# A change to a kernel

A Trainium2 kernel in Tile for eight cores. Each change is traced through the code before it is run; then its result is given, and at the end why.

## The kernel

This version passes the check below. Lines that stand in the diff are not repeated here, as marked.

~~~python
import concourse.bass as bass
from concourse import mybir
BF = mybir.dt.bfloat16
F32 = mybir.dt.float32
AF = mybir.ActivationFunctionType
ALU = mybir.AluOpType
N = 3327
F = 256
L = 416
NK = 26
DUP = 7 * L
GROUPS = [(0, 256), (256, 160)]
TILES = {0: [0, 1], 1: [2, 3, 4]}
TCOL = [(0, 128), (128, 128), (256, 128), (384, 16), (400, 16)]
EPS = 1e-5
K2 = 32
def input_shard_spec():
    return {}
def kernel(tc, ins, outs):
    nc = tc.nc
    out = outs[0]
    ins = {k: v[tuple(slice(None) for _ in v.shape)] for k, v in ins.items()}
    pid = nc.sync.partition_id()
    row0 = nc.s_assert_within(pid * L - (pid + 1) // 8, 0, N - L, skip_runtime_bounds_check_because="the core index is below 8")
# ... lines 25 to 32 stand in the diff
        nc.vector.memset(xn[:, 3, :], 0.0)
        nc.sync.dma_start(out=xn[:, 0:3, :], in_=ins["x"][bass.ds(row0, 384), :].rearrange("(t p) f -> p t f", p=128))
        nc.sync.dma_start(out=xn[0:32, 3, :], in_=ins["x"][bass.ds(row0 + 384, 32), :])
        def load_w(name, eng):
# ... lines 37 to 45 stand in the diff
        def load_adj(s0, s1, c0):
            n = s1 - s0
# ... lines 48 to 85 stand in the diff
                                fill=1.0, base=0, channel_multiplier=1)
        ident = cp.tile([128, 128], BF, name="ident")
        nc.vector.tensor_copy(ident[:], identf[:])
        Cm = cp.tile([128, 2, F], BF, name="Cm")
        nc.vector.memset(Cm[:], -1.0 / F)
        for h in range(2):
            nc.vector.tensor_scalar(Cm[:, h, h * 128:(h + 1) * 128], identf[:], 1.0, -1.0 / F, ALU.mult, ALU.add)
        ones = cp.tile([128, 128], BF, name="ones")
        nc.vector.memset(ones[:], 1.0)
        onef = cp.tile([1, 1], F32, name="onef")
        nc.vector.memset(onef[:], 1.0)
        avg = cp.tile([128, 1], BF, name="avg")
# ... lines 98 to 107 stand in the diff
        xr = cp.tile([128, 2, L], BF, name="xr")
        yb = cp.tile([128, 2, L], BF, name="yb")
        hT = cp.tile([128, 2, L], BF, name="hT")
        ra = cp.tile([128, 2, L], F32, name="ra")
        rb = cp.tile([128, 2, L], F32, name="rb")
        tt = cp.tile([128, 2, L], F32, name="tt")
        rstd = cp.tile([128, 5], F32, name="rstd")
        dinv = cp.tile([128, 5], F32, name="dinv")
        invdeg_b = cp.tile([128, L], F32, name="invdeg_b")
# ... lines 117 to 129 stand in the diff
                return lambda g: nat[0:(128 if g < 3 else 32), g, r * L + t * 128:r * L + t * 128 + 128]
            tp = kt - 24
            return lambda g: natr[0:(128 if g < 3 else 32), g, tp, :]
        order = [t * 8 + r for r in range(8) for t in range(3)] + [24, 25]
        def transpose_adj(kts):
            for a in range(0, len(kts), 2):
                pair = kts[a:a + 2]
                p = ps([128, 2, 512], BF)
                for b, kt in enumerate(pair):
                    src = cols_of(kt)
                    for g in range(4):
# ... lines 141 to 157 stand in the diff
                s = TCOL[t][0]
                for fi in range(2):
                    mm(v[:, t:t + 1], sq[:, fi, s:s + 128], avg[:], fi == 0, fi == 1)
            a, b = ts[0], ts[-1] + 1
            sd = wp.tile([128, 5], F32, name="sd")
            nc.scalar.activation(sd[:, a:b], v[:, a:b], AF.Sqrt, bias=epst[:])
            nc.vector.reciprocal(rstd[:, a:b], sd[:, a:b])
        def bcast(g, col, dst):
            c0, n = GROUPS[g]
            p = ps([128, 256])
            for t in TILES[g]:
                s, w = TCOL[t]
                mm(p[:, s - c0:s - c0 + w], col[0:w, t:t + 1].to_broadcast([w, 128]), identf[0:w, 0:w], True, True)
            nc.vector.tensor_copy(dst, p[:, 0:n])
        with tc.collective(replica_groups=[list(range(8))],
                           shared_outs=[t[:] for e in evs for t in e], sems=28) as cc:
            nsem = [0]
            def exchange(l, t, src):
# ... lines 176 to 216 stand in the diff
            for t in range(4):
                w = 128 if t < 3 else 32
                for h in range(2):
                    nc.tensor.transpose(p[:, h, t * 128:t * 128 + w], xn[0:w, t, h * 128:(h + 1) * 128], ident[0:w, 0:w])
            nc.vector.tensor_copy(yb[:], p[:, :, 0:L])
            nc.scalar.activation(xr[:], p[:, :, 0:L], AF.Copy)
            p = ps([128, 4, F], BF)
            for c in range(4):
                for h in range(2):
                    nc.tensor.transpose(p[:, c, h * 128:(h + 1) * 128], lW[:, h, c * 128:(c + 1) * 128], ident[:])
            nc.vector.tensor_copy(lT[:], p[:])
            p = ps([128, 2, F])
            for co in range(2):
# ... lines 230 to 258 stand in the diff
            nc.vector.reciprocal(degc[:], degc[:])
            nc.vector.reciprocal(dinv[:], scol[:])
            nc.scalar.activation(dinv[:], dinv[:], AF.Sqrt)
            for g in range(2):
                c0, n = GROUPS[g]
                bcast(g, degc, invdeg_b[:, c0:c0 + n])
                bcast(g, dinv, dinv_b[:, c0:c0 + n])
            rstd_b = cp.tile([128, L], F32, name="rstd_b")
# ... lines 267 to 402 stand in the diff
                    p = ps([128, F], BF)
                    for h in range(2):
# ... lines 405 to 440 stand in the diff
                    for fi in range(2):
                        mm(p[0:w, :], yb[:, fi, s:s + w], Cm[:, fi, :], fi == 0, fi == 1)
                    ss = wp.tile([128, 1], F32, name="ss")
                    junk = wp.tile([128, F], F32, name="junk")
                    nc.scalar.activation(junk[0:w, :], p[0:w, :], AF.Square, accum_out=ss[0:w, :])
                    nc.scalar.activation(ss[0:w, :], ss[0:w, :], AF.Sqrt, bias=epst[0:w, :], scale=1.0 / F)
# ... lines 447 to 465 stand in the diff
~~~

## The check

Each version is built for the chip and then run in the instruction-level simulator with its race detector on. The run must end, and the outputs must be finite and agree with the reference within bounds. A version can fail by a data race, a semaphore race, a deadlock, NaN or inf, wrong values, a read of memory that it has not written, or a refusal by the build. The simulator fills memory that was never written with NaN and refuses most reads of bytes that still belong to an earlier tile. Tile gives a tile its slot at its first write; tiles of one tag take their slots in the order in which the code first writes them, while other ready work may be reordered; a deadlock over slots is found when the kernel is built.

## Change 1, to the kernel above

~~~diff
--- before.py
+++ after.py
@@ -25,8 +25,8 @@
     with tc.sbuf_pool(name="const", bufs=1) as cp, \
          tc.sbuf_pool(name="ov", bufs=1) as ov, \
          tc.sbuf_pool(name="work", bufs=2) as wp, \
-         tc.psum_pool(name="po", bufs=2) as po, \
-         tc.psum_pool(name="pw", bufs=6) as pw:
+         tc.psum_pool(name="po", bufs=1) as po, \
+         tc.psum_pool(name="pw", bufs=4) as pw:
         def ps(shape, dt=F32):
             return pw.tile(shape, dt, tag="w", name="w")
         xn = cp.tile([128, 4, F], BF, name="xn")
@@ -37,9 +37,8 @@
             t = cp.tile([128, 2, ins[name].shape[1]], BF, name="w_" + name)
             eng.dma_start(out=t[:], in_=ins[name].rearrange("(h p) f -> p h f", p=128))
             return t
-        nW = load_w("L0_gnn_neigh_W", nc.gpsimd)
-        lW = load_w("L0_gnn_lin_W", nc.gpsimd)
-        late = []
+        lW = load_w("L0_gnn_lin_W", nc.sync)
+        nW = load_w("L0_gnn_neigh_W", nc.sync)
         nat = ov.tile([128, 4, 8 * L], BF, name="nat", offset=0)
         nc.gpsimd.memset(nat[:, :, DUP:DUP + 1], 0.0)
         adj = ins["adj"]
@@ -48,38 +47,33 @@
             nc.sync.dma_start(out=nat[:, 0:3, s0:s1], in_=adj[bass.ds(row0, 384), c0:c0 + n].rearrange("(t p) f -> p t f", p=128))
             nc.sync.dma_start(out=nat[0:32, 3, s0:s1], in_=adj[bass.ds(row0 + 384, 32), c0:c0 + n])
         natr = cp.tile([128, 4, 2, 128], BF, name="natr")
-        for q in range(4):
-            for tp in range(2):
-                src = nat[:, :, q * 832:(q + 1) * 832].rearrange("p g (r q) -> p g r q", r=2)[:, :, :, 384 + tp * 16:400 + tp * 16]
-                dst = natr[:, :, tp, q * 32:(q + 1) * 32].rearrange("p g (r q) -> p g r q", r=2)
-                late.append((q, dst, src))
         load_adj(0, 832, 0)
         load_adj(832, 1664, 832)
         load_adj(1664, 2496, 1664)
         load_adj(2496, 2912, 2496)
         load_adj(2913, 3328, 2912)
-        for q, dst, src in late:
-            for a, b, w in ((0, 3, 128), (3, 4, 32)):
-                nc.gpsimd.tensor_copy(dst[0:w, a:b], src[0:w, a:b])
-        Wp = load_w("L1_gnn_W_proj", nc.gpsimd)
-        Wg = load_w("L1_gnn_W_gcn", nc.gpsimd)
-        W1n = load_w("L2_gnn_W1", nc.gpsimd)
-        W31 = load_w("L3_gnn_W1", nc.gpsimd)
-        W32 = load_w("L3_gnn_W2", nc.gpsimd)
-        W33 = load_w("L3_gnn_W3", nc.gpsimd)
+        for q in range(4):
+            for tp in range(2):
+                src = nat[:, :, q * 832:(q + 1) * 832].rearrange("p g (r q) -> p g r q", r=2)[:, :, :, 384 + tp * 16:400 + tp * 16]
+                dst = natr[:, :, tp, q * 32:(q + 1) * 32].rearrange("p g (r q) -> p g r q", r=2)
+                for a, b, w in ((0, 3, 128), (3, 4, 32)):
+                    nc.gpsimd.tensor_copy(dst[0:w, a:b], src[0:w, a:b])
+        VN = ["L1_gnn_b_proj", "L1_gnn_b_gcn", "L3_gnn_b1", "L3_gnn_g1", "L3_gnn_be1", "L3_gnn_g2", "L3_gnn_be2"]
+        vrow = cp.tile([len(VN), F], BF, name="vrow")
+        for i, v in enumerate(VN):
+            nc.sync.dma_start(out=vrow[i:i + 1, :], in_=ins[v].unsqueeze(0))
+        Wp = load_w("L1_gnn_W_proj", nc.sync)
+        Wg = load_w("L1_gnn_W_gcn", nc.sync)
+        W1n = load_w("L2_gnn_W1", nc.sync)
         b2 = cp.tile([K2, F], BF, name="b2")
-        nc.gpsimd.dma_start(out=b2[:], in_=ins["L2_gnn_b"])
-        VN = ["L1_gnn_b_proj", "L1_gnn_b_gcn", "L3_gnn_b1", "L3_gnn_g1", "L3_gnn_be1", "L3_gnn_g2", "L3_gnn_be2"]
-        vbf = cp.tile([128, len(VN), 2], BF, name="vbf")
-        for i, v in enumerate(VN):
-            nc.gpsimd.dma_start(out=vbf[:, i, :], in_=ins[v].rearrange("(h p) -> p h", p=128))
-        vf = cp.tile([128, len(VN), 2], F32, name="vf")
-        nc.vector.tensor_copy(vf[:], vbf[:])
-        bproj, bgcn, b31, g1, be1, g2, be2 = [vf[:, i, :] for i in range(len(VN))]
+        nc.sync.dma_start(out=b2[:], in_=ins["L2_gnn_b"])
+        W31 = load_w("L3_gnn_W1", nc.sync)
+        W32 = load_w("L3_gnn_W2", nc.sync)
+        W33 = load_w("L3_gnn_W3", nc.sync)
         RN = ["L3_gnn_b1", "L3_gnn_b2", "L3_gnn_b3", "L3_gnn_g3", "L3_gnn_be3"]
         rows = cp.tile([128, len(RN), F], BF, name="rows")
         for i, v in enumerate(RN):
-            nc.gpsimd.dma_start(out=rows[:, i, :], in_=ins[v].unsqueeze(0).to_broadcast([128, F]))
+            nc.sync.dma_start(out=rows[:, i, :], in_=ins[v].unsqueeze(0).to_broadcast([128, F]))
         identf = cp.tile([128, 128], F32, name="identf")
         nc.gpsimd.memset(identf[:], 0.0)
         nc.gpsimd.affine_select(out=identf[:], in_=identf[:], pattern=[[-1, 128]], compare_op=ALU.not_equal,
@@ -98,10 +92,13 @@
         nc.vector.memset(avg[:], 1.0 / F)
         epst = cp.tile([128, 1], F32, name="epst")
         nc.vector.memset(epst[:], EPS)
+        vbf = cp.tile([128, len(VN), 2], BF, name="vbf")
+        vf = cp.tile([128, len(VN), 2], F32, name="vf")
+        bproj, bgcn, b31, g1, be1, g2, be2 = [vf[:, i, :] for i in range(len(VN))]
         adjT = cp.tile([128, NK, L], BF, name="adjT")
         nadjT = ov.tile([128, NK, L], BF, name="nadjT", offset=26624)
         W2 = cp.tile([128, 2 * K2, F], BF, name="W2")
-        evs = [[cp.tile([128, 8, F], BF, name=f"ev{l}_{t}") for t in range(3)] + [cp.tile([128, 2, F], BF, name=f"ev{l}_3")]
+        evs = [[cp.tile([128, 8, F + 2], BF, name=f"ev{l}_{t}") for t in range(3)] + [cp.tile([128, 2, F + 2], BF, name=f"ev{l}_3")]
                for l in range(2)]
         sq = cp.tile([128, 2, 544], BF, name="sq")
         nc.gpsimd.memset(sq[:, :, L:544], 0.0)
@@ -117,13 +114,6 @@
         dinv_b = cp.tile([128, L], F32, name="dinv_b")
         def mm(o, l, r, first, last):
             nc.tensor.matmul(o, l, r, start=first, stop=last)
-        ncopy = [0]
-        def evac(o, i):
-            ncopy[0] += 1
-            if ncopy[0] % 5 in (0, 2):
-                nc.scalar.activation(o, i, AF.Copy)
-            else:
-                nc.vector.tensor_copy(o, i)
         def cols_of(kt):
             if kt < 24:
                 t, r = divmod(kt, 8)
@@ -141,17 +131,18 @@
                         w = 128 if g < 3 else 32
                         nc.tensor.transpose(p[:, b, g * 128:g * 128 + w], src(g), ident[0:w, 0:w])
                 for b, kt in enumerate(pair):
-                    evac(adjT[:, kt, :], p[:, b, 0:L])
+                    nc.vector.tensor_copy(adjT[:, kt, :], p[:, b, 0:L])
         def center(g):
             c0, n = GROUPS[g]
-            yc = ps([128, 2, 256])
+            yc = [ps([128, 512]) for _ in range(2)]
             for fo in range(2):
                 for fi in range(2):
-                    mm(yc[:, fo, 0:n], Cm[:, fi, fo * 128:(fo + 1) * 128], yb[:, fi, c0:c0 + n], fi == 0, fi == 1)
-            return yc
+                    mm(yc[fo][:, 0:n], Cm[:, fi, fo * 128:(fo + 1) * 128], yb[:, fi, c0:c0 + n], fi == 0, fi == 1)
+            return [y[:, 0:n] for y in yc]
         def stats(g, yc):
             c0, n = GROUPS[g]
-            nc.scalar.activation(sq[:, :, c0:c0 + n], yc[:, :, 0:n], AF.Square)
+            for fo in (1, 0):
+                nc.scalar.activation(sq[:, fo, c0:c0 + n], yc[fo], AF.Square)
             ts = TILES[g]
             v = ps([128, 8])
             for t in ts:
@@ -176,41 +167,52 @@
                 sem = cc.sems[nsem[0]]
                 nsem[0] += 1
                 dst = evs[l % 2][t]
+                dv = dst[:, :, 0:src.shape[-1]]
                 if t < 3:
-                    cc.remote_dma_broadcast_einops(dst[:], src, remote_sem=sem, repeat="R p f -> S p R f")
+                    cc.remote_dma_broadcast_einops(dv, src, remote_sem=sem, repeat="R p f -> S p R f")
                 else:
-                    cc.remote_dma_broadcast_einops(dst[:], src, remote_sem=sem, repeat="R p t f -> S (R p) t f")
+                    cc.remote_dma_broadcast_einops(dv, src, remote_sem=sem, repeat="R p t f -> S (R p) t f")
                 cc.wait_inc(sem, 16, acquire=[dst[:]])
-            def project(l, g, src, W, fin):
+            def project(l, g, src, W, fin, tag=False):
                 for t in [x for x in TILES[g] if x < 3]:
                     s, w = TCOL[t]
                     p = ps([128, F])
                     for fi in range(2):
                         mm(p[:], src[:, fi, s:s + w], W[:, fi, :], fi == 0, fi == 1)
-                    snd = wp.tile([128, F], BF, name=f"snd{t}")
-                    fin(snd[:], p[:], t, 128)
-                    exchange(l, t, snd[:])
+                    snd = wp.tile([128, F + 2], BF, name=f"snd{t}")
+                    fin(snd[:, 0:F], p[:], t, 128)
+                    if tag:
+                        nc.gpsimd.tensor_copy(snd[:, F:F + 2].bitcast(F32), dinv[:, t:t + 1])
+                    exchange(l, t, snd[:, 0:(F + 2 if tag else F)])
                 if g == 1:
                     p = ps([128, 2, F])
                     for t in (3, 4):
                         s, w = TCOL[t]
                         for fi in range(2):
                             mm(p[0:16, t - 3, :], src[:, fi, s:s + w], W[:, fi, :], fi == 0, fi == 1)
-                    snd = wp.tile([16, 2, F], BF, name="snd3")
+                    snd = wp.tile([16, 2, F + 2], BF, name="snd3")
                     for t in (3, 4):
-                        fin(snd[:, t - 3, :], p[0:16, t - 3, :], t, 16)
-                    exchange(l, 3, snd[:])
-            def aggregate(l, g, A, extra=None):
-                c0, n = GROUPS[g]
-                o = po.tile([128, 2, 256], F32, tag="o", name="o")
+                        fin(snd[:, t - 3, 0:F], p[0:16, t - 3, :], t, 16)
+                        if tag:
+                            nc.gpsimd.tensor_copy(snd[:, t - 3, F:F + 2].bitcast(F32), dinv[0:16, t:t + 1])
+                    exchange(l, 3, snd[:, :, 0:(F + 2 if tag else F)])
+            def aggregate(l, A, extra=None):
                 e = evs[l % 2]
-                for fo in range(2):
-                    if extra is not None:
-                        mm(o[:, fo, 0:n], b2[:, fo * 128:(fo + 1) * 128], extra[:, c0:c0 + n], True, False)
-                    for kt in range(NK):
-                        lhs = e[kt // 8][:, kt % 8, fo * 128:(fo + 1) * 128]
-                        mm(o[:, fo, 0:n], lhs, A[:, kt, c0:c0 + n], kt == 0 and extra is None, kt == NK - 1)
-                return o
+                o = [[po.tile([128, 512], F32, tag=f"o{g}{fo}", name=f"o{g}{fo}") for fo in range(2)] for g in range(2)]
+                def part(g, kts):
+                    c0, n = GROUPS[g]
+                    for fo in range(2):
+                        if extra is not None and kts[0] == 0:
+                            mm(o[g][fo][:, 0:n], b2[:, fo * 128:(fo + 1) * 128], extra[:, c0:c0 + n], True, False)
+                        for kt in kts:
+                            mm(o[g][fo][:, 0:n], e[kt // 8][:, kt % 8, fo * 128:(fo + 1) * 128], A[:, kt, c0:c0 + n],
+                               kt == 0 and extra is None, kt == NK - 1)
+                for t in range(2):
+                    for g in range(2):
+                        part(g, range(t * 8, t * 8 + 8))
+                for g in range(2):
+                    part(g, range(16, NK))
+                    yield g, [x[:, 0:GROUPS[g][1]] for x in o[g]]
             M0 = cp.tile([128, 2, F], BF, name="M0")
             lT = cp.tile([128, 4, F], BF, name="lT")
             p = ps([128, 2, 512], BF)
@@ -230,29 +232,39 @@
                 for d in range(2):
                     mm(p[:, co, :], nW[:, d, co * 128:(co + 1) * 128], lT[:, 2 + d, :], d == 0, d == 1)
             nc.vector.tensor_copy(M0[:], p[:])
+            p = ps([128, 2, 16], BF)
+            for h in range(2):
+                nc.tensor.transpose(p[:, h, 0:len(VN)], vrow[:, h * 128:(h + 1) * 128], ident[0:len(VN), 0:len(VN)])
+            nc.vector.tensor_copy(vbf[:].rearrange("p v h -> p h v"), p[:, :, 0:len(VN)])
+            nc.vector.tensor_copy(vf[:], vbf[:])
             def scaled(dst, p, t, w):
                 nc.vector.tensor_scalar(dst, p, rstd[0:w, t:t + 1], None, ALU.mult)
             def relu_evac(g, yc):
                 c0, n = GROUPS[g]
-                nc.vector.tensor_scalar(hT[:, :, c0:c0 + n], yc[:, :, 0:n], 0.0, None, ALU.max)
+                for fo in range(2):
+                    nc.vector.tensor_scalar(hT[:, fo, c0:c0 + n], yc[fo], 0.0, None, ALU.max)
             for g in range(2):
                 yc = center(g)
                 relu_evac(g, yc)
                 stats(g, yc)
                 project(0, g, hT, M0, scaled)
             transpose_adj(order)
+            sh = cp.tile([128, 3, 2], F32, name="sh")
+            jk = ov.tile([128, 4 * L], BF, name="jk", offset=26624)
+            for hf in range(2):
+                for t in range(3):
+                    nc.scalar.activation(jk[:], nat[:, t, hf * 4 * L:(hf + 1) * 4 * L], AF.Copy, accum_out=sh[:, t, hf:hf + 1])
             sp_ = ps([128, 512])
             for i, kt in enumerate(order):
-                mm(sp_[:, 0:L], ones[:], adjT[:, kt, :], i == 0, i == NK - 1)
-            srow = cp.tile([1, L], F32, name="srow")
-            nc.vector.tensor_copy(srow[:], sp_[0:1, 0:L])
+                mm(sp_[:, 0:32], ones[:], adjT[:, kt, 384:L], i == 0, i == NK - 1)
+            srow = cp.tile([1, 32], F32, name="srow")
+            nc.vector.tensor_copy(srow[:], sp_[0:1, 0:32])
             pcol = ps([128, 8])
             scol = cp.tile([128, 5], F32, name="scol")
             nc.vector.memset(scol[:], 1.0)
-            for t in range(5):
-                s, w = TCOL[t]
-                mm(pcol[0:w, t:t + 1], srow[:, s:s + w], onef[:], True, True)
-            nc.vector.tensor_copy(scol[:, 0:3], pcol[:, 0:3])
+            for t in range(3, 5):
+                mm(pcol[0:16, t:t + 1], srow[:, (t - 3) * 16:(t - 2) * 16], onef[:], True, True)
+            nc.vector.tensor_tensor(scol[:, 0:3], sh[:, :, 0], sh[:, :, 1], ALU.add)
             nc.vector.tensor_copy(scol[0:16, 3:5], pcol[0:16, 3:5])
             degc = cp.tile([128, 5], F32, name="degc")
             nc.vector.tensor_scalar(degc[:], scol[:], 1.0, None, ALU.add)
@@ -267,136 +279,148 @@
             for g in range(2):
                 c0, n = GROUPS[g]
                 bcast(g, rstd, rstd_b[:, c0:c0 + n])
-                p = ps([128, 2, 256])
-                for fo in range(2):
+                for fo in range(2):
+                    p = ps([128, 512])
                     for fi in range(2):
-                        mm(p[:, fo, 0:n], lT[:, fi, fo * 128:(fo + 1) * 128], hT[:, fi, c0:c0 + n], fi == 0, fi == 1)
-                nc.vector.tensor_tensor(tt[:, :, c0:c0 + n], p[:, :, 0:n], rstd_b[:, c0:c0 + n].unsqueeze(1).to_broadcast([128, 2, n]), ALU.mult)
+                        mm(p[:, 0:n], lT[:, fi, fo * 128:(fo + 1) * 128], hT[:, fi, c0:c0 + n], fi == 0, fi == 1)
+                    nc.vector.tensor_tensor(tt[:, fo, c0:c0 + n], p[:, 0:n], rstd_b[:, c0:c0 + n], ALU.mult)
                 nc.gpsimd.tensor_tensor(ra[:, :, c0:c0 + n], tt[:, :, c0:c0 + n], xr[:, :, c0:c0 + n], ALU.add)
+            h2T = cp.tile([128, 2, L], BF, name="h2T")
+            def plain(dst, p, t, w):
+                nc.vector.tensor_copy(dst, p)
+            for g, o in aggregate(0, adjT):
+                c0, n = GROUPS[g]
+                gs = slice(c0, c0 + n)
+                for fo in range(2):
+                    nc.vector.tensor_tensor(tt[:, fo, gs], o[fo], invdeg_b[:, gs], ALU.mult)
+                    nc.vector.tensor_tensor(yb[:, fo, gs], tt[:, fo, gs], ra[:, fo, gs], ALU.add)
+                nc.gpsimd.tensor_tensor(ra[:, :, gs], tt[:, :, gs], ra[:, :, gs], ALU.add)
+                yc = center(g)
+                relu_evac(g, yc)
+                stats(g, yc)
+                bcast(g, rstd, rstd_b[:, gs])
+                q = wp.tile([128, 2, 256], F32, name="q", tag="u")
+                for fo in range(2):
+                    p = ps([128, 512])
+                    for fi in range(2):
+                        mm(p[:, 0:n], Wp[:, fi, fo * 128:(fo + 1) * 128], hT[:, fi, gs], fi == 0, fi == 1)
+                    nc.vector.tensor_tensor(q[:, fo, 0:n], p[:, 0:n], rstd_b[:, gs], ALU.mult)
+                    nc.scalar.activation(h2T[:, fo, gs], q[:, fo, 0:n], AF.Tanh, bias=bproj[:, fo:fo + 1])
+                project(1, g, h2T, Wg, plain, tag=True)
             for a in range(0, NK, 2):
-                u = wp.tile([128, 2, L], F32, name="u")
+                u = wp.tile([128, 2, L], F32, name="u", tag="u")
                 nc.vector.scalar_tensor_tensor(u[:], adjT[:, a:a + 2, :], 0.0, adjT[:, a:a + 2, :], ALU.max, ALU.mult)
                 nc.scalar.activation(nadjT[:, a:a + 2, :], u[:], AF.Tanh)
             W2s = ins["L2_gnn_W2"].rearrange("k (h p) f -> p (k h) f", p=128)
             for a in range(0, 2 * K2, 8):
                 nc.sync.dma_start(out=W2[:, a:a + 8, :], in_=W2s[:, a:a + 8, :])
-            h2T = cp.tile([128, 2, L], BF, name="h2T")
-            def plain(dst, p, t, w):
-                nc.vector.tensor_copy(dst, p)
-            for g in range(2):
+            nodes = cp.tile([K2, L], BF, name="nodes")
+            nodeu = cp.tile([128, L], BF, name="nodeu")
+            r2 = cp.tile([128, 5], F32, name="r2")
+            W1r = cp.tile([128, 2, 4, K2], BF, name="W1r")
+            nc.gpsimd.tensor_copy(W1r[:], W1n[:].unsqueeze(2).to_broadcast([128, 2, 4, K2]))
+            zT = ov.tile([128, K2, 2, 160], BF, name="zT", offset=0)
+            for g, o in aggregate(1, nadjT):
                 c0, n = GROUPS[g]
                 gs = slice(c0, c0 + n)
-                o = aggregate(0, g, adjT)
-                nc.vector.tensor_tensor(tt[:, :, gs], o[:, :, 0:n], invdeg_b[:, gs].unsqueeze(1).to_broadcast([128, 2, n]), ALU.mult)
-                nc.vector.tensor_tensor(yb[:, :, gs], tt[:, :, gs], ra[:, :, gs], ALU.add)
+                for fo in range(2):
+                    nc.vector.tensor_scalar(tt[:, fo, gs], o[fo], bgcn[:, fo:fo + 1], 0.0, ALU.add, ALU.max)
+                    nc.vector.tensor_tensor(yb[:, fo, gs], tt[:, fo, gs], ra[:, fo, gs], ALU.add)
                 nc.gpsimd.tensor_tensor(ra[:, :, gs], tt[:, :, gs], ra[:, :, gs], ALU.add)
                 yc = center(g)
                 relu_evac(g, yc)
-                stats(g, yc)
-                bcast(g, rstd, rstd_b[:, gs])
-                p = ps([128, 2, 256])
-                for fo in range(2):
-                    for fi in range(2):
-                        mm(p[:, fo, 0:n], Wp[:, fi, fo * 128:(fo + 1) * 128], hT[:, fi, gs], fi == 0, fi == 1)
-                q = wp.tile([128, 2, 256], F32, name="q")
-                nc.vector.tensor_tensor(q[:, :, 0:n], p[:, :, 0:n], rstd_b[:, gs].unsqueeze(1).to_broadcast([128, 2, n]), ALU.mult)
-                for fo in range(2):
-                    nc.scalar.activation(h2T[:, fo, gs], q[:, fo, 0:n], AF.Tanh, bias=bproj[:, fo:fo + 1])
-                project(1, g, h2T, Wg, plain)
-            nodes = cp.tile([K2, L], BF, name="nodes")
-            nodeu = cp.tile([K2, L], BF, name="nodeu")
-            r2 = cp.tile([128, 5], F32, name="r2")
-            zT = ov.tile([128, K2, 2, 160], BF, name="zT", offset=0)
-            for g in range(2):
-                c0, n = GROUPS[g]
-                gs = slice(c0, c0 + n)
-                o = aggregate(1, g, nadjT)
-                for fo in range(2):
-                    nc.vector.tensor_scalar(tt[:, fo, gs], o[:, fo, 0:n], bgcn[:, fo:fo + 1], 0.0, ALU.add, ALU.max)
-                nc.vector.tensor_tensor(yb[:, :, gs], tt[:, :, gs], ra[:, :, gs], ALU.add)
-                nc.gpsimd.tensor_tensor(ra[:, :, gs], tt[:, :, gs], ra[:, :, gs], ALU.add)
-                yc = center(g)
-                relu_evac(g, yc)
+                p = ps([128, 512])
+                for fi in range(2):
+                    mm(p[:, 0:n], W1r[:, fi].rearrange("p a k -> p (a k)"), hT[:, fi, gs], fi == 0, fi == 1)
+                nc.vector.tensor_copy(nodeu[:, gs], p[:, 0:n])
                 stats(g, yc)
                 a, b = TILES[g][0], TILES[g][-1] + 1
                 nc.vector.tensor_tensor(r2[:, a:b], rstd[:, a:b], rstd[:, a:b], ALU.mult)
                 bcast(g, rstd, rstd_b[:, gs])
-                p = ps([128, 256])
-                for fi in range(2):
-                    mm(p[0:K2, 0:n], W1n[:, fi, :], hT[:, fi, gs], fi == 0, fi == 1)
-                nc.vector.tensor_copy(nodeu[:, gs], p[0:K2, 0:n])
-                nc.vector.tensor_tensor(nodes[:, gs], p[0:K2, 0:n], rstd_b[0:K2, gs], ALU.mult)
-            acc = [po.tile([128, F], F32, tag="o", name="acc") for t in range(2)]
-            for k in range(K2):
-                p = ps([128, 512])
-                mm(p[:, 0:L], ident[0:K2, k:k + 1].to_broadcast([K2, 128]), nodeu[:], True, True)
-                nb = wp.tile([128, L], BF, name="nb")
-                nc.scalar.activation(nb[:], p[:, 0:L], AF.Copy)
-                z0 = wp.tile([128, 2, 256], BF, name="z0")
-                nc.vector.tensor_tensor(z0[:], hT[:, :, 0:256], nb[:, 0:256].unsqueeze(1).to_broadcast([128, 2, 256]), ALU.mult)
-                nc.vector.tensor_tensor(zT[:, k], hT[:, :, 256:L], nb[:, 256:L].unsqueeze(1).to_broadcast([128, 2, 160]), ALU.mult)
-                for t in range(2):
-                    for h in range(2):
-                        mm(acc[t][:], z0[:, h, t * 128:(t + 1) * 128], W2[:, 2 * k + h, :], k == 0 and h == 0, k == K2 - 1 and h == 1)
+                nc.vector.tensor_tensor(nodes[:, gs], nodeu[0:K2, gs], rstd_b[0:K2, gs], ALU.mult)
+            dj = cp.tile([128, NK], F32, name="dj")
+            for t in range(4):
+                e = evs[1][t]
+                nc.gpsimd.tensor_copy(dj[:, t * 8:t * 8 + e.shape[1]], e[:, :, F:F + 2].bitcast(F32).rearrange("p r o -> p (r o)"))
+            apT = ov.tile([128, NK, L], BF, name="apT", offset=26624)
+            acc = [po.tile([128, F], F32, tag=f"o0{t}", name=f"acc{t}") for t in range(2)]
+            for k4 in range(0, K2, 4):
+                pk = [ps([128, 512]) for _ in range(4)]
+                for i in range(4):
+                    q = slice(32 * i, 32 * i + 32)
+                    nc.tensor.matmul(pk[i][:, 0:L], ident[q, 32 * i + k4 + i:32 * i + k4 + i + 1].to_broadcast([K2, 128]), nodeu[q, :],
+                                     start=True, stop=True, tile_position=(32 * i, 0))
+                for i in range(4):
+                    k = k4 + i
+                    nb = wp.tile([128, L], BF, name="nb", bufs=4)
+                    nc.scalar.activation(nb[:], pk[i][:, 0:L], AF.Copy)
+                    z0 = wp.tile([128, 2, 256], BF, name="z0", bufs=4)
+                    nc.vector.tensor_tensor(z0[:], hT[:, :, 0:256], nb[:, 0:256].unsqueeze(1).to_broadcast([128, 2, 256]), ALU.mult)
+                    nc.vector.tensor_tensor(zT[:, k], hT[:, :, 256:L], nb[:, 256:L].unsqueeze(1).to_broadcast([128, 2, 160]), ALU.mult)
+                    for t in range(2):
+                        for h in range(2):
+                            mm(acc[t][:], z0[:, h, t * 128:(t + 1) * 128], W2[:, 2 * k + h, :], k == 0 and h == 0, k == K2 - 1 and h == 1)
             for t in range(2):
-                snd = wp.tile([128, F], BF, name=f"snd{t}")
-                nc.vector.tensor_scalar(snd[:], acc[t][:], r2[:, t:t + 1], None, ALU.mult)
-                exchange(2, t, snd[:])
-            p2 = ps([128, 2, 256])
+                snd = wp.tile([128, F + 2], BF, name=f"snd{t}")
+                nc.vector.tensor_scalar(snd[:, 0:F], acc[t][:], r2[:, t:t + 1], None, ALU.mult)
+                exchange(2, t, snd[:, 0:F])
+            p2 = [po.tile([128, 512], F32, tag=f"o1{fo}", name=f"p2{fo}") for fo in range(2)]
             for fo in range(2):
                 for k in range(K2):
                     for h in range(2):
-                        mm(p2[:, fo, 0:160], W2[:, 2 * k + h, fo * 128:(fo + 1) * 128], zT[:, k, h, :], k == 0 and h == 0, k == K2 - 1 and h == 1)
+                        mm(p2[fo][:, 0:160], W2[:, 2 * k + h, fo * 128:(fo + 1) * 128], zT[:, k, h, :], k == 0 and h == 0, k == K2 - 1 and h == 1)
             p2s = cp.tile([128, 2, 160], BF, name="p2s")
-            nc.vector.tensor_copy(p2s[:], p2[:, :, 0:160])
+            for fo in range(2):
+                nc.vector.tensor_copy(p2s[:, fo, :], p2[fo][:, 0:160])
             p = ps([128, F], BF)
             for h in range(2):
                 nc.tensor.transpose(p[:, h * 128:(h + 1) * 128], p2s[:, h, 0:128], ident[:])
-            snd = wp.tile([128, F], BF, name="snd2")
-            nc.vector.tensor_scalar(snd[:], p[:], r2[:, 2:3], None, ALU.mult)
-            exchange(2, 2, snd[:])
+            snd = wp.tile([128, F + 2], BF, name="snd2")
+            nc.vector.tensor_scalar(snd[:, 0:F], p[:], r2[:, 2:3], None, ALU.mult)
+            exchange(2, 2, snd[:, 0:F])
             p = ps([128, 2, F], BF)
             for t in range(2):
                 for h in range(2):
                     nc.tensor.transpose(p[0:16, t, h * 128:(h + 1) * 128], p2s[:, h, 128 + t * 16:144 + t * 16], ident[:])
-            snd = wp.tile([16, 2, F], BF, name="snd3")
+            snd = wp.tile([16, 2, F + 2], BF, name="snd3")
             for t in range(2):
-                nc.vector.tensor_scalar(snd[:, t, :], p[0:16, t, :], r2[0:16, 3 + t:4 + t], None, ALU.mult)
-            exchange(2, 3, snd[:])
-            W32g = cp.tile([128, 2, F], BF, name="W32g")
-            W33g = cp.tile([128, 2, F], BF, name="W33g")
-            cd = [ov.tile([128, 5, F], F32, name=f"cd{i}", offset=26624 + i * 5120) for i in range(3)]
-            y3n = ov.tile([128, 5, F], F32, name="y3n", offset=41984)
+                nc.vector.tensor_scalar(snd[:, t, 0:F], p[0:16, t, :], r2[0:16, 3 + t:4 + t], None, ALU.mult)
+            exchange(2, 3, snd[:, :, 0:F])
+            for kt in range(NK):
+                ap_ = wp.tile([128, L], BF, name="ap_")
+                nc.gpsimd.tensor_tensor(ap_[:], adjT[:, kt, :], dinv_b[:], ALU.mult)
+                nc.vector.tensor_scalar(apT[:, kt, :], ap_[:], dj[:, kt:kt + 1], None, ALU.mult)
+            W32c = cp.tile([128, 2, F], BF, name="W32c")
+            W33c = cp.tile([128, 2, F], BF, name="W33c")
+            Wsc = cp.tile([128, 2, F], BF, name="Wsc")
+            y3n = cp.tile([128, 5, F], F32, name="y3n")
             crow = [rows[:, 0, :]]
-            for Wx, Wxg, gg, be_i, ri in ((W32, W32g, g1, 4, 1), (W33, W33g, g2, 6, 2)):
+            for Wx, Wxc, gg, be_i, ri in ((W32, W32c, g1, 4, 1), (W33, W33c, g2, 6, 2)):
                 for h in range(2):
-                    nc.vector.tensor_scalar(Wxg[:, h, :], Wx[:, h, :], gg[:, h:h + 1], None, ALU.mult)
+                    nc.vector.tensor_scalar(Wsc[:, h, :], Wx[:, h, :], gg[:, h:h + 1], None, ALU.mult)
+                p = ps([128, 2, F])
+                for co in range(2):
+                    for h in range(2):
+                        mm(p[:, co, :], Cm[:, h, co * 128:(co + 1) * 128], Wsc[:, h, :], h == 0, h == 1)
+                nc.vector.tensor_copy(Wxc[:], p[:])
                 p = ps([128, F])
                 for h in range(2):
                     mm(p[:], vbf[:, be_i, h:h + 1].to_broadcast([128, 128]), Wx[:, h, :], h == 0, h == 1)
                 c = cp.tile([128, F], F32, name=f"crow{ri}")
                 nc.vector.tensor_tensor(c[:], p[:], rows[:, ri, :], ALU.add)
                 crow.append(c[:])
-            for i in range(3):
-                for t in range(5):
-                    nc.gpsimd.tensor_scalar(cd[i][:, t, :], crow[i], dinv[:, t:t + 1], None, ALU.mult)
-            rd = cp.tile([128, 5], F32, name="rd")
             def affine(i):
                 def f(dst, p, t, w):
-                    nc.vector.scalar_tensor_tensor(dst, p, rd[0:w, t:t + 1], cd[i][0:w, t, :], ALU.mult, ALU.add)
+                    nc.vector.scalar_tensor_tensor(dst, p, rstd[0:w, t:t + 1], crow[i][0:w, :], ALU.mult, ALU.add)
                 return f
-            def rd_of(g):
-                a, b = TILES[g][0], TILES[g][-1] + 1
-                nc.vector.tensor_tensor(rd[:, a:b], rstd[:, a:b], dinv[:, a:b], ALU.mult)
-            for g in range(2):
+            for g, o in aggregate(2, adjT, extra=nodes):
                 c0, n = GROUPS[g]
                 gs = slice(c0, c0 + n)
-                o = aggregate(2, g, adjT, extra=nodes)
-                nc.vector.scalar_tensor_tensor(yb[:, :, gs], o[:, :, 0:n], 0.0, ra[:, :, gs], ALU.max, ALU.add)
+                for fo in range(2):
+                    nc.vector.scalar_tensor_tensor(yb[:, fo, gs], o[fo], 0.0, ra[:, fo, gs], ALU.max, ALU.add)
                 yc = center(g)
                 relu_evac(g, yc)
                 stats(g, yc)
-                rd_of(g)
                 project(3, g, hT, W31, affine(0))
                 for t in TILES[g]:
                     s, w = TCOL[t]
@@ -405,36 +429,31 @@
                         nc.tensor.transpose(p[0:w, h * 128:(h + 1) * 128], yb[:, h, s:s + w], ident[:])
                     nc.vector.tensor_tensor(y3n[0:w, t, :], p[0:w, :], rows[0:w, 4, :], ALU.add)
                 bcast(g, rstd, rstd_b[:, gs])
-                p = ps([128, 2, 256])
-                for fo in range(2):
+                for fo in range(2):
+                    p = ps([128, 512])
                     for fi in range(2):
-                        mm(p[:, fo, 0:n], W31[:, fi, fo * 128:(fo + 1) * 128], hT[:, fi, gs], fi == 0, fi == 1)
-                nc.vector.tensor_tensor(rb[:, :, gs], p[:, :, 0:n], rstd_b[:, gs].unsqueeze(1).to_broadcast([128, 2, n]), ALU.mult)
-                for fo in range(2):
+                        mm(p[:, 0:n], W31[:, fi, fo * 128:(fo + 1) * 128], hT[:, fi, gs], fi == 0, fi == 1)
+                    nc.vector.tensor_tensor(rb[:, fo, gs], p[:, 0:n], rstd_b[:, gs], ALU.mult)
                     nc.gpsimd.tensor_scalar(rb[:, fo, gs], rb[:, fo, gs], b31[:, fo:fo + 1], None, ALU.add)
-            for step, (Wxg, gg, bb) in enumerate(((W32g, g1, be1), (W33g, g2, be2))):
-                for g in range(2):
+            for step, (Wxc, gg, bb) in enumerate(((W32c, g1, be1), (W33c, g2, be2))):
+                for g, o in aggregate(3 + step, apT):
                     c0, n = GROUPS[g]
                     gs = slice(c0, c0 + n)
-                    o = aggregate(3 + step, g, adjT)
-                    nc.vector.scalar_tensor_tensor(tt[:, :, gs], o[:, :, 0:n], 0.0, dinv_b[:, gs].unsqueeze(1).to_broadcast([128, 2, n]), ALU.max, ALU.mult)
-                    nc.vector.tensor_tensor(yb[:, :, gs], tt[:, :, gs], rb[:, :, gs], ALU.add)
+                    for fo in range(2):
+                        nc.vector.scalar_tensor_tensor(yb[:, fo, gs], o[fo], 0.0, rb[:, fo, gs], ALU.max, ALU.add)
                     yc = center(g)
-                    nc.vector.tensor_copy(hT[:, :, gs], yc[:, :, 0:n])
                     stats(g, yc)
-                    rd_of(g)
-                    project(4 + step, g, hT, Wxg, affine(1 + step))
+                    project(4 + step, g, yb, Wxc, affine(1 + step))
                     bcast(g, rstd, rstd_b[:, gs])
-                    nc.vector.tensor_tensor(tt[:, :, gs], yc[:, :, 0:n], rstd_b[:, gs].unsqueeze(1).to_broadcast([128, 2, n]), ALU.mult)
                     for fo in range(2):
+                        nc.vector.tensor_tensor(tt[:, fo, gs], yc[fo], rstd_b[:, gs], ALU.mult)
                         nc.gpsimd.tensor_scalar(rb[:, fo, gs], tt[:, fo, gs], gg[:, fo:fo + 1], bb[:, fo:fo + 1], ALU.mult, ALU.add)
-            for g in range(2):
+            for g, o in aggregate(5, apT):
                 c0, n = GROUPS[g]
                 gs = slice(c0, c0 + n)
-                o = aggregate(5, g, adjT)
-                nc.vector.scalar_tensor_tensor(tt[:, :, gs], o[:, :, 0:n], 0.0, dinv_b[:, gs].unsqueeze(1).to_broadcast([128, 2, n]), ALU.max, ALU.mult)
-                nc.vector.tensor_tensor(yb[:, :, gs], tt[:, :, gs], rb[:, :, gs], ALU.add)
-                snd3 = wp.tile([16, 2, F], BF, name="snd3")
+                for fo in range(2):
+                    nc.vector.scalar_tensor_tensor(yb[:, fo, gs], o[fo], 0.0, rb[:, fo, gs], ALU.max, ALU.add)
+                snd3 = wp.tile([16, 2, F + 2], BF, name="snd3")
                 for t in TILES[g]:
                     s, w = TCOL[t]
                     p = ps([128, F])
@@ -447,19 +466,19 @@
                     nc.vector.reciprocal(ss[0:w, :], ss[0:w, :])
                     nc.vector.scalar_tensor_tensor(junk[0:w, :], p[0:w, :], ss[0:w, :], rows[0:w, 3, :], ALU.mult, ALU.mult)
                     if t < 3:
-                        snd = wp.tile([128, F], BF, name=f"snd{t}")
-                        nc.vector.tensor_tensor(snd[:], junk[:], y3n[:, t, :], ALU.add)
-                        exchange(6, t, snd[:])
+                        snd = wp.tile([128, F + 2], BF, name=f"snd{t}")
+                        nc.vector.tensor_tensor(snd[:, 0:F], junk[:], y3n[:, t, :], ALU.add)
+                        exchange(6, t, snd[:, 0:F])
                     else:
-                        nc.vector.tensor_tensor(snd3[:, t - 3, :], junk[0:w, :], y3n[0:w, t, :], ALU.add)
+                        nc.vector.tensor_tensor(snd3[:, t - 3, 0:F], junk[0:w, :], y3n[0:w, t, :], ALU.add)
                 if g == 1:
-                    exchange(6, 3, snd3[:])
+                    exchange(6, 3, snd3[:, :, 0:F])
             fin = evs[6 % 2]
             ov = out[0:DUP, :].rearrange("(r q) f -> q r f", q=L)
             for t in range(3):
-                nc.sync.dma_start(out=ov[t * 128:(t + 1) * 128], in_=fin[t][:, 0:7, :])
+                nc.sync.dma_start(out=ov[t * 128:(t + 1) * 128], in_=fin[t][:, 0:7, 0:F])
                 r0 = DUP - 1 + t * 128
-                nc.sync.dma_start(out=out[r0:r0 + 128, :], in_=fin[t][:, 7, :])
+                nc.sync.dma_start(out=out[r0:r0 + 128, :], in_=fin[t][:, 7, 0:F])
             for r in range(8):
                 r0 = r * L + 384 - (r == 7)
-                nc.sync.dma_start(out=out[r0:r0 + 32, :].rearrange("(t p) f -> p t f", p=16), in_=fin[3][r * 16:(r + 1) * 16, :, :])
+                nc.sync.dma_start(out=out[r0:r0 + 32, :].rearrange("(t p) f -> p t f", p=16), in_=fin[3][r * 16:(r + 1) * 16, :, 0:F])
~~~

### Trace

1. The diff, hunk by hunk.
- Pools: `po` becomes bufs=1 with tags `o00`, `o01`, `o10`, `o11`, `pw` goes from 6 to 4.
- Loads: weights, `b2`, `rows` move from `nc.gpsimd` to `nc.sync`; natr copies inline; `vrow` is new.
- `vbf`/`vf` are filled later, through PE transposes of `vrow`; `evs` rows widen to F+2.
- `evac` is removed; `center` returns two PSUM tiles; `stats` runs per fo.
- `exchange`/`project` send F or F+2 columns, with `dinv` as tag; `aggregate` becomes a generator.
- Degrees come from `jk`/`sh`.
- Layer 2 uses replicated `W1r`/`nodeu` and `tile_position`; `dj` and `apT` are new.
- Layer 3 uses `Wsc`, `W32c`, `W33c`; `cd` and `rd` go. Final sends use `0:F`.

2. PSUM banks. `po` has four tags of one bank each and `pw` four slots, so 8 banks. `ps([128,512])` F32 is 2048 bytes, one bank. `acc` takes `o00`,`o01`; `p2` takes `o10`,`o11`. It fits exactly.

3. Can four `pw` slots deadlock? In the `step` loop, `yc` holds two until the `tt` multiply after `bcast`. `v` takes a third and is freed by the ACT Sqrt. `project`'s p takes a slot, is evacuated by `affine`, which needs `rstd` from `v` only, and is freed. `bcast` frees its own. At most two other tiles are needed at once, and slots come from a free pool, so progress holds. In the k4 loop `pk` takes all four; `nb` reads each and needs nothing from `pw`. In layer 2, yc(2)+p+v make four; `nodeu`'s copy and ACT free them before `bcast`.

4. `po` with bufs=1. The first write of `o[0][0]` in aggregate(1) waits for aggregate(0)'s DVE reads, which depend only on earlier work. `acc` waits for aggregate(1) g=0's reads, `p2` for g=1's. Aggregate(2) waits for the `snd` and `p2s` reads. No cycle.

5. Accumulation. Group (g,fo) has its own bank. Trips: kt 0..7, 8..15, 16..25. Start is at kt 0, or on the `b2` matmul when `kts[0] == 0`; stop is at kt 25. Interleaving g does not touch another group's bits, because the Trainium skill's PSUM page limits the clear to one bank.

6. Load queue. A cast during DMA is GpSimd-only, so do the moved loads cast? The passing lines load `x`, `adj` and `L2_gnn_W2` on `nc.sync` into BF tiles, so those inputs are bf16. The others' dtypes are not printed; nothing printed sets them apart.

7. `vrow` is [7,256] with every row written. The transposes write `p[:, h, 0:7]` with stride 16. An odd count zeroes the half-word after the last element, per the PSUM page; that is column 7, unused. `vbf` gets v[h*128+p] at [p,v,h], as before. `vf` is copied before `bproj` is read.

8. Overlay. `nat` is 4*3328*2 = 26624 bytes at 0. `jk` is 3328 bytes at 26624, before `nadjT` (21632 bytes) and then `apT` at the same place. Tile accesses to overlapping areas run in code order: jk's last write precedes nadjT's first, and `apT`'s first write follows aggregate(1) in the code. `zT` needs 20480 bytes over `nat`, whose last reads are the transposes and `jk` copies. No cyclic wait appears.

9. Degrees. `hf` 0 sums columns 0..1663, 1 sums 1664..3327, including the zero DUP column. This equals the old sum over adjT[:, kt, i]. Rows 384..415 use the PE: srow[0:16] goes to column 3, [16:32] to column 4. `scol` was set to 1.0, so the remaining partitions are finite.

10. SBUF, close to the limit. Const tiles before `adjT`: about 18142. adjT 21632, W2 32768, evs 2*(3*4128+1032) = 26832 bring 99374. sq 2176, xr/yb/hT 4992, ra/rb/tt 9984, rows of scalars 40, invdeg_b and dinv_b 3328: 119894. M0, lT 3072; sh, srow, scol, degc 192; rstd_b, h2T 3328; nodes, nodeu 1664; r2, W1r, dj, p2s 1276; Wsc and W3xc 3072; y3n 5120; crow 2048: 139666. Work: sd 40, snd 3096+2064, u/q shared 6656, nb 3328, z0 4096, ap_ 1664, ss 8, junk 2048 = 23000. ov 48256. Total 210922, about 211456 with 32-byte rounding, under about 208 KiB. It fits by about 1.5 KB.

11. Tag bytes. `snd[:, F:F+2].bitcast(F32)` starts at byte 512; in `snd3` the second row starts at 516, so 1028: both 4-byte aligned. All 258 columns are written before the tagged send. In `evs` the row step is 258 elements, 129 F32 words. For `dj`, the merge `"p r o -> p (r o)"` joins step 129 with a dimension of one, a single-step pattern; whether the builder's rearrange takes it is not shown.

12. Does a peer's exchange(3) overwrite `evs[1]` before the gpsimd `dj` read? Exchange(2) here does not depend on `dj`, so no chain orders it. But `dv = dst[:, :, 0:src.shape[-1]]` with an F-wide source writes columns 0..255 for l=3 and l=5; `dj` reads 256..257, written only at l=1. No overlap.

13. Data columns: does a peer's l+1 send hit `evs` still read by aggregate(l-1)? The sender needs kt 16..25 of level l, including this core's t=2 and 3, sent after its g=1 of aggregate(l-1). Reads are complete. For l=2 the sends follow both groups through `hT` and `nodeu`. 28 semaphores serve 7*4 exchanges, each waited at 16.

14. Replicated nodes. `W1r` gives 4*32 = 128 output rows, so nodeu[32i+k] repeats row k. For k4=0,i=0 the column is 0; for k4=16,i=2, 64+18 within q 64..95; for k4=28,i=3, 96+31 = 127. The selected row is k = k4+i. Four row tiles write four `pk` banks, which avoids the row-tile collision.

15. Algebra. apT[j,i] = adj·dinv_i·dinv_j, and `dj` follows evs's kt order, with 24+tp on partitions R*16+p as `natr`. dinv is positive, so folding it through relu holds. Cm is symmetric, so `Cm` times `Wsc` replaces centring. Then `rstd` and `crow` match the former `rd` and `cd`. Rounding changes slightly in bf16.

16. Rank. No certain fault was found. The riskiest new access is the `dj` read against later remote writes, closed by `dv = dst[:, :, 0:src.shape[-1]]`. What remains is a build refusal over the `dj` rearrange, the narrow SBUF margin, or input dtypes. The forecast is a pass.

Verdict before the run: it passes the check (chance of passing: 77 in 100).

### Result

The version produced NaN or inf.

~~~text
concourse.bass_interp.WorkerFailure: Worker process crashed during simulation: 1 (exit code 1), 2 (exit code 1), 3 (exit code 1), 4 (exit code 1), 6 (exit code 1), 7 (exit code 1), 8 (exit code 1)
Worker 1 raised bass_rust.NonfiniteError: snd0_694 has 1 nan elements, 0.0030281007751937986%
(The other workers' errors are in this exception's `raised`, and on stderr.)
~~~

## Trying a fix

Worker 1 reports one NaN element in `snd0_694`, 0.0030281% of the tile: exactly 1 of 128 × 258, the widened `snd{t}`. The other workers' errors are not printed. `project(1, ..., tag=True)` writes `dinv` through `snd[:, F:F + 2].bitcast(F32)`, then `exchange` sends all 258 columns as BF. A finite F32 has arbitrary low 16 bits; read as BF, bits 14 to 7 all set with a nonzero fraction make NaN, about 254 patterns in 65536 per row. The bitcast tag line set it off. Step 11 checked its alignment, not its value. `snd3` and the `dj` read share the slip. The repair tried here sends genuine bf16 numbers and aims to keep the precision: a rounded part and its remainder fill the same two columns and are added on arrival.

~~~diff
--- before.py
+++ after.py
@@ -183,5 +183,5 @@
                     fin(snd[:, 0:F], p[:], t, 128)
                     if tag:
-                        nc.gpsimd.tensor_copy(snd[:, F:F + 2].bitcast(F32), dinv[:, t:t + 1])
+                        nc.gpsimd.tensor_copy(snd[:, F:F + 2], dhl[:, t, :])
                     exchange(l, t, snd[:, 0:(F + 2 if tag else F)])
                 if g == 1:
@@ -195,5 +195,5 @@
                         fin(snd[:, t - 3, 0:F], p[0:16, t - 3, :], t, 16)
                         if tag:
-                            nc.gpsimd.tensor_copy(snd[:, t - 3, F:F + 2].bitcast(F32), dinv[0:16, t:t + 1])
+                            nc.gpsimd.tensor_copy(snd[:, t - 3, F:F + 2], dhl[0:16, t, :])
                     exchange(l, 3, snd[:, :, 0:(F + 2 if tag else F)])
             def aggregate(l, A, extra=None):
@@ -272,4 +272,7 @@
             nc.vector.reciprocal(dinv[:], scol[:])
             nc.scalar.activation(dinv[:], dinv[:], AF.Sqrt)
+            dhl = cp.tile([128, 5, 2], BF, name="dhl")
+            nc.vector.tensor_copy(dhl[:, :, 0], dinv[:])
+            nc.vector.scalar_tensor_tensor(dhl[:, :, 1], dhl[:, :, 0], -1.0, dinv[:], ALU.mult, ALU.add)
             for g in range(2):
                 c0, n = GROUPS[g]
@@ -342,5 +345,5 @@
             for t in range(4):
                 e = evs[1][t]
-                nc.gpsimd.tensor_copy(dj[:, t * 8:t * 8 + e.shape[1]], e[:, :, F:F + 2].bitcast(F32).rearrange("p r o -> p (r o)"))
+                nc.gpsimd.tensor_tensor(dj[:, t * 8:t * 8 + e.shape[1]], e[:, :, F], e[:, :, F + 1], ALU.add)
             apT = ov.tile([128, NK, L], BF, name="apT", offset=26624)
             acc = [po.tile([128, F], F32, tag=f"o0{t}", name=f"acc{t}") for t in range(2)]
~~~

Both sent columns are now ordinary finite bf16 values, and their sum restores `dinv` to about 16 significant bits, finer than the bf16 `apT` built from it. Send widths, semaphores and PSUM stay as they were. `dhl` adds 20 bytes, at most 32 after rounding, against a margin near 1.5 KB. The remaining risk is a fault later in the run that the NaN hid: the `dj` read beside later remote writes, or an error in layers 2 and 3. Chance of passing: 77 in 100.

The patched version passed the check.

The patched version passed the simulator's check and was not run on a chip. The patch cures the fault for the check and keeps the 258-column send; it gives up the low bits of the `dinv` values that are sent and read into `dj`. "`snd3` and the `dj` read share the slip" is false for `dj`: that read took both halves as one finite F32 and changed only to match the new format. No run tested the `snd3` hunk alone.

## Why change 1 failed

The message shows the deciding rule: a non-finite element fails, and it is judged in BF, the dtype in which the send reads `snd0`. Before the change no fp32 word lay in a bf16 send: `exchange` sent F columns of bf16 values, and `dinv` stayed on its own core, used through `rd`, `cd` and `dinv_b`.

The Trainium skill's DMA page makes a cast where dtypes differ, or where the destination is float32r. Here both ends are BF, so the bits travel whole and `e[:, :, F:F + 2].bitcast(F32)` restores `dinv`.

On a chip. Only the checker objects to this; by the code and the pages no harm to the result on a chip follows (not run).

The trace in hindsight. Step 11 is where it went wrong. It checked offsets 512 and 1028, that all 258 columns are written, and the merge in `"p r o -> p (r o)"`. It did not ask what the halves mean to a reader in BF, although `exchange(l, t, snd[:, 0:(F + 2 if tag else F)])` has no bitcast. With 128 low halves in each of three full tiles and 32 more in `snd3`, 416 per core, about 1.6 NaN patterns per core are expected if the bits are spread evenly.

Step 16 forecast a pass, which the run refuted. It named the `dj` read against later remote writes as the riskiest access, and it left as doubts the `dj` rearrange, the SBUF margin and the input dtypes. The failing kernel reached simulation, so the build took the rearrange and the space, and the patched version passed with the same remote writes beside its `dj` read. The parts of step 10 do add up to 210922 bytes.

To carry over. When a change packs fp32 words into a bf16 tile by bitcast, check every later access in the bf16 view: the low half is arbitrary bits and can be a NaN to a checker that tests elements by the dtype of the access.
